# A change to a kernel

A Trainium2 kernel in Tile. Each change is traced through the code before it is run; then its result is given, and at the end why.

## The inputs

From the reference program:

~~~python
kernel_name = 'mk_gnn_preln_d1_gnn_r8_719f78'
~~~

The reference program's inputs, by name, type and shape:

~~~text
x: float32 [12500, 128]
src: int32 [212500]
dst: int32 [212500]
edge_attr_128: float32 [212500, 128]
edge_weight1: float32 [212500, 1]
L0_gnn_Wq: float32 [128, 128]
L0_gnn_bq: float32 [128]
L0_gnn_Wk: float32 [128, 128]
L0_gnn_bk: float32 [128]
L0_gnn_Wv: float32 [128, 128]
L0_gnn_bv: float32 [128]
L0_gnn_Wo: float32 [128, 128]
L0_gnn_bo: float32 [128]
L0_gnn_lam: float32 []
~~~

## The kernel

This version passes the check below. Parts that the changes do not touch are left out, as marked.

~~~python
from contextlib import ExitStack
import concourse.bass as bass
import concourse.tile as tile
from concourse import mybir
from concourse._compat import with_exitstack
F32 = mybir.dt.float32
BF = mybir.dt.bfloat16
I32 = mybir.dt.int32
AF = mybir.ActivationFunctionType
ALU = mybir.AluOpType
AX = mybir.AxisListType
PSUM = bass.MemoryType.PSUM
DRAM = bass.MemoryType.DRAM
HEADS = 8
DIM = 16
SCALE = 0.25
EPS = 1e-5
SLOPE = 0.1
FAR = 1e30
@with_exitstack
def general_path(ctx: ExitStack, tc: tile.TileContext, x, src, dst, edge_attr,
                              edge_weight, Wq, bq, Wk, bk, Wv, bv, Wo, bo, lam, out):
    nc = tc.nc
    N, F = x.shape
    E = src.shape[0]
    P = 128
    NH = -(-N // P)
    NREST = N - (NH - 1) * P
    NPART, NFIN = 14, 7
    assert F == P and NH % NPART == 0 and NH % NFIN == 0
    J = E // P
    EREST = E - J * P
    B = 4
    assert J % B == 0 and 0 < EREST < P
    C = 16
# ... lines 36 to 38 left out
    R = 32
    LOG, ATT, DST = 24, 24, 25
    consts = ctx.enter_context(tc.tile_pool(name="consts", bufs=1))
    dram = ctx.enter_context(tc.tile_pool(name="dram", bufs=1, space=DRAM))
# ... lines 43 to 45 left out
    jp = consts.tile([P, P], I32, name="jp")
    nc.gpsimd.iota(jp, pattern=[[1, P]], base=0, channel_multiplier=-1)
    ident = consts.tile([P, P], F32, name="ident")
    nc.vector.tensor_scalar(ident, jp, 0.0, None, op0=ALU.is_equal)
# ... lines 50 to 52 left out
    nc.vector.tensor_scalar(ident_hi, ident, float(P), None, op0=ALU.mult)
    earlier = consts.tile([P, P], F32, name="earlier")
    nc.vector.tensor_scalar(earlier, jp, 0.0, None, op0=ALU.is_lt)
    later = consts.tile([P, P], F32, name="later")
    nc.vector.tensor_scalar(later, jp, 0.0, None, op0=ALU.is_gt)
    slots = consts.tile([P, P], BF, name="slots")
    nc.gpsimd.iota(slots, pattern=[[1, P]], base=0, channel_multiplier=0,
                   allow_small_or_imprecise_dtypes=True)
# ... lines 61 to 72 left out
    for lo in range(0, NH, NPART):
# ... lines 74 to 87 left out
    with tc.tile_pool(name="wload", bufs=2) as wload, \
            tc.tile_pool(name="wps", bufs=2, space=PSUM) as wps:
        for w, to in ((Wq, wqv[:, 0, :]), (Wv, wqv[:, 1, :]), (Wk, wk), (Wo, wo)):
# ... lines 91 to 95 left out
    edges = tc.alloc_tile_pool(name="edges", bufs=1)
# ... lines 97 to 101 left out
    att = edges.tile([P, J + 1], F32, name="att")
# ... lines 103 to 105 left out
    with tc.tile_pool(name="prep", bufs=1) as prep:
        nc.vector.memset(dst_i[:, J:], 0)
        per_edge(dst, dst_i)
        part = prep.tile([P, J + 1], I32, name="part")
# ... lines 110 to 112 left out
        part = prep.tile([P, J + 1], I32, name="part2")
        nc.vector.tensor_single_scalar(part, dst_i, 7, op=ALU.logical_shift_right)
        nc.vector.tensor_copy(hi_b, part)
        per_edge(src, src_i)
        weight = prep.tile([P, J + 1], F32, name="weight")
# ... lines 118 to 122 left out
        blank = prep.tile([P, C * R], F32, name="blank")
# ... lines 124 to 135 left out
    with tc.tile_pool(name="node", bufs=2) as node, \
            tc.tile_pool(name="node_ps", bufs=2, space=PSUM) as node_ps, \
            tc.tile_pool(name="hist", bufs=4) as hist, \
            tc.tile_pool(name="hist_ps", bufs=1, space=PSUM) as hist_ps:
        for lo in range(0, NH, NPART):
# ... lines 141 to 172 left out
        upto = hist.tile([P, NH], F32, name="upto", bufs=1)
        nc.vector.tensor_tensor_scan(upto, degree, zeros, 0.0, op0=ALU.add, op1=ALU.add)
        before_ps = hist_ps.tile([P, 1], F32, name="before_ps")
        nc.tensor.matmul(before_ps, later, upto[:, NH - 1:NH], start=True, stop=True)
        before = hist.tile([P, 1], F32, name="before", bufs=1)
        nc.vector.tensor_copy(before, before_ps)
        nc.vector.tensor_scalar(end, upto, before, None, op0=ALU.add)
        nc.vector.tensor_sub(start, end, degree)
    def to_rows(pool, at, shape, name):
# ... lines 182 to 192 left out
    with tc.tile_pool(name="work", bufs=3) as work, \
            tc.tile_pool(name="tables", bufs=3) as tables, \
            tc.tile_pool(name="edge_ps", bufs=1, space=PSUM) as edge_ps:
        whole = edge_attr[:J * P, :].rearrange("(p j) f -> p j f", p=P)
        table = start
        for j, nb, p in groups:
# ... lines 199 to 225 left out
            at = work.tile([P, 2, B], F32, name="at")
# ... lines 227 to 230 left out
                same = work.tile([P, P], F32, name="same", bufs=2)
# ... lines 232 to 256 left out
            line = work.tile([P, B, R], F32, name="line")
# ... lines 258 to 270 left out
    W = 512
    NB = W // P
    lists = ordered.rearrange("(g s e c) r -> s e g (c r)", g=4, s=NS, e=P)
    kept = states.rearrange("(g s e c) r -> s e g c r", g=4, s=NS, e=P)
    with tc.tile_pool(name="scan", bufs=2) as scan, \
            tc.tile_pool(name="scan_ps", bufs=2, space=PSUM) as scan_ps, \
            tc.tile_pool(name="back_ps", bufs=2, space=PSUM) as back_ps:
        last_d, last_m, last_den, last_num = None, None, None, None
        for s in range(NS):
            ls = scan.tile([P, 4, C, R], F32, name="ls", bufs=3)
            nc.sync.dma_start(ls.rearrange("p g c r -> p g (c r)"), lists[s])
            for c0 in range(0, C, NB):
                logit = scan.tile([P, NB, 4 * R], F32, name="logit")
                weight = scan.tile([P, NB, 4 * R], F32, name="weight")
# ... lines 285 to 289 left out
                l_ps = scan_ps.tile([P, W], F32, name="l_ps")
# ... lines 291 to 308 left out
                far = scan.tile([P, W], F32, name="far")
# ... lines 310 to 314 left out
                keep = scan.tile([P, W], F32, name="keep")
# ... lines 316 to 319 left out
                ew = scan.tile([P, W], F32, name="ew")
                nc.vector.tensor_mul(ew, e, a_ps)
                den = scan.tile([P, W], F32, name="den")
                num = scan.tile([P, W], F32, name="num")
# ... lines 324 to 338 left out
    with tc.tile_pool(name="ends", bufs=1) as ends, \
            tc.tile_pool(name="fin", bufs=2) as fin, \
            tc.tile_pool(name="fin_ps", bufs=2, space=PSUM) as fin_ps:
# ... lines 342 to 344 left out
        some = ends.tile([P, NH], F32, name="some")
        nc.vector.tensor_scalar(some, degree, 0.0, None, op0=ALU.is_gt)
# ... lines 347 to 355 left out
        rows = to_rows(ends, spot, [P, 4, NH], "rows")
        for lo in range(0, NH, NFIN):
            st = fin.tile([P, NFIN, 4, 3 * R], F32, name="st", bufs=3)
# ... lines 359 to 363 left out
            part = slice(lo, lo + NFIN)
# ... lines 365 to 373 left out
            sums = fin.tile([P, 2, NFIN, LOG], F32, name="sums")
# ... lines 375 to 394 left out
            nc.vector.tensor_mul(h.rearrange("p n (h d) -> p (n h) d", d=DIM),
                                 v_sb[:, part, :].rearrange("p n (h d) -> p (n h) d", d=DIM),
                                 score.rearrange("p n h -> p (n h)")[:, :, None]
                                 .to_broadcast([P, NFIN * HEADS, DIM]))
            y = fin.tile([P, NFIN, F], F32, name="y")
            for i in range(0, NFIN, B):
                nb = min(B, NFIN - i)
                h_ps = fin_ps.tile([P, B, P], F32, name="h_ps")
                for b in range(nb):
                    nc.tensor.transpose(h_ps[:, b, :], h[:, i + b, :], ident)
                hT = fin.tile([P, B, P], F32, name="hT")
                nc.scalar.copy(hT[:, :nb], h_ps[:, :nb])
# ... lines 407 to 410 left out
                o = fin.tile([P, B, F], F32, name="o")
                nc.scalar.copy(o[:, :nb], o_ps[:, :nb])
                nc.vector.scalar_tensor_tensor(o[:, :nb], o[:, :nb], SLOPE, o[:, :nb], op0=ALU.mult,
# ... lines 414 to 420 left out
def ordered_path(ctx: ExitStack, tc: tile.TileContext, flag, x, src, dst, edge_attr, edge_weight,
                 Wq, bq, Wk, bk, Wv, bv, Wo, bo, lam, out):
    nc = tc.nc
    N, F = x.shape
    E = src.shape[0]
    P = 128
    NI = -(-N // P)
    NP = P * NI
    BE, JN = 512, 4
    NB = -(-E // BE)
    S = 5
    T = (NB + S - 1) // S
    G = T - 1
    RB = 4
    RW = NB // RB
    RC = RB * BE
    EL = E - (NB - 1) * BE
    assert S * G + 1 == NB and NB % RB == 0 and EL % JN == 0
    W = 42
# ... lines 440 to 445 stand in the diff
    LAST = N // 2 - (NU - 1) * P
    assert NI % 2 == 0 and NU % CU == 0 and N % 2 == 0 and 96 <= LAST < P
# ... lines 448 to 455 stand in the diff
        return t + 2 if len(of) == 1 and t < T else None
    dram = ctx.enter_context(tc.tile_pool(name="dram", bufs=1, space=DRAM))
# ... lines 458 to 466 stand in the diff
    ident = consts.tile([P, P], F32, name="ident")
    nc.vector.tensor_scalar(ident, jp, 0.0, None, op0=ALU.is_equal)
    third = consts.tile([P, 1], F32, name="third")
    threes = consts.tile([P, W], F32, name="threes")
    nc.gpsimd.iota(threes, pattern=[[3, W]], base=0, channel_multiplier=-1,
                   allow_small_or_imprecise_dtypes=True)
    nc.vector.tensor_scalar(threes, threes, 0.0, None, op0=ALU.is_le)
    nc.vector.tensor_reduce(third, threes, AX.X, ALU.add)
    before = consts.tile([P, 1], F32, name="before")
# ... lines 476 to 490 stand in the diff
    b3 = consts.tile([3, 3, F], BF, name="b3")
    bv3, bk3, bo3 = [b3[:, i, None, :].to_broadcast([3, JN, F]) for i in range(3)]
# ... lines 493 to 501 stand in the diff
    for to in ends_t:
# ... lines 503 to 508 stand in the diff
    load = edges.enter_context(tc.tile_pool(name="load", bufs=2))
    pinned = {}
    def pin(inst):
        engine = str(inst.ins.engine)
        if engine in pinned:
            tc.add_manual_dep(inst.ins, pinned[engine], mybir.DependencyInfo(
                mybir.DependencyClass.NoSync, mybir.DependencyReason.DATA), reason="in order")
        pinned[engine] = inst.ins.name
        return inst
    def rows_in(to, t, q):
        top, cut = (RW - 1) * RC, 96
        pin(q.dma_start(to[0:cut, :], t[:cut * RC].rearrange("(r c) -> r c", c=RC)))
        pin(q.dma_start(to[cut:RW - 1, :], t[cut * RC:top].rearrange("(r c) -> r c", c=RC)))
        pin(q.dma_start(to[RW - 1:RW, :E - top], t[None, top:E]))
    qqs, st, eas, behind, base_v = {}, {}, {}, {}, {}
    def block_rows(t):
        lo = t if t < G else t - 1
        return lo, slice(0, S * G) if t < G else slice(1, S * G + 1)
    def fetch(t):
        if t >= T:
            return
        at, part = block_rows(t)
# ... lines 531 to 543 stand in the diff
        win = st[t]["win"] = load.tile([K3, S, F], BF, name="win")
        for s in range(S):
            pin(nc.sync.dma_start(win[:, s, :], q3_table[bass.ds(base_v[t][s] * 3, K3), :]))
    def fetch_edges(g):
        if g < S * T:
            ea = load.tile([P, JN * F], F32, name="ea", bufs=EA)
            b0 = (g % S * G + g // S) * BE
            n = min(BE, E - b0)
            if n < BE:
# ... lines 553 to 556 left out
    def gather(g):
        if g < S * T:
            qq = gath.tile([P, JN, 2, F], F32, name="qq")
            for j in range(JN):
                rows = pin(nc.gpsimd.indirect_dma_start(
                    out=qq[:, j, 0, :], out_offset=None, in_=q_table,
                    in_offset=bass.IndirectOffsetOnAxis(
                        ap=src_i[:, g % S * G + g // S, j:j + 1], axis=0)))
                if (g - LOOK, j) in behind:
                    tc.add_manual_dep(rows.ins, behind[g - LOOK, j], mybir.DependencyInfo(
# ... lines 567 to 569 left out
    def units(t, lo, n, c):
        return t[lo * 2 * P:(lo + n) * 2 * P, :].rearrange("(u p k) c -> p u (k c)", p=P, k=2)
    def nodes_in(to, lo, n, q):
        to = to.rearrange("p (u k) f -> p u (k f)", k=2)
# ... lines 574 to 578 left out
        pin(q.dma_start(to[:, :full, :], units(x, lo, full, F)))
    with tc.tile_pool(name="prep", bufs=1) as prep, \
            tc.tile_pool(name="node", bufs=2) as node, \
            tc.tile_pool(name="prep_ps", bufs=2, space=PSUM) as prep_ps, \
            tc.tile_pool(name="node_ps", bufs=3, space=PSUM) as node_ps:
        lam_sb = prep.tile([RW, 1], F32, name="lam_sb")
        pin(nc.sync.dma_start(lam_sb, lam[None, :].to_broadcast([RW, 1])))
        w_in = prep.tile([P, 4, F], F32, name="w_in")
        pin(nc.sync.dma_start(w_in[:, 0, :], Wq))
        src_r = prep.tile([RW, RC], I32, name="src_r", tag="step")
        nc.gpsimd.memset(src_r[96:, :], 0)
        weight = prep.tile([RW, RC], F32, name="weight")
        nc.gpsimd.memset(weight[96:, :], 1.0)
        dst_r = prep.tile([RW, RC + 2], I32, name="dst_r")
        nc.gpsimd.memset(dst_r[96:, :], N)
        nc.gpsimd.memset(dst_r[:, 0:1], -1)
        xq = prep.tile([P, NI, F], F32, name="xq")
        LOADS = [0, 2, 4] + list(range(CU, NU + 1, CU))
        for lo, hi in zip(LOADS, LOADS[1:]):
            nodes_in(xq[:, 2 * lo:2 * hi, :], lo, hi - lo, nc.sync)
            if lo == 0:
                pin(nc.sync.dma_start(bq_all, bq[None, :].to_broadcast([P, F])))
        rows_in(src_r, src, nc.sync)
        rows_in(weight, edge_weight.rearrange("e o -> (e o)"), nc.sync)
        rows_in(dst_r[:, 1:RC + 1], dst, nc.sync)
        pin(nc.gpsimd.dma_start(dst_r[1:, 0:1], dst[RC - 1:(RW - 1) * RC:RC, None]))
        pin(nc.gpsimd.dma_start(dst_r[:RW - 1, RC + 1:], dst[RC:(RW - 1) * RC + 1:RC, None]))
        b_row = prep.tile([1, 3, F], F32, name="b_row")
        for i, b in enumerate((bv, bk, bo)):
            pin(nc.sync.dma_start(b_row[:, i, :], b[None, :]))
        due = prep.tile([1, T, S], F32, name="due")
        nc.gpsimd.iota(due, pattern=[[RATE, T], [START, S]], base=0, channel_multiplier=0,
# ... lines 611 to 619 stand in the diff
        pin(nc.sync.dma_start(tops[:, T - 1:, S - 1:S], dst[None, E - 1:E, None]))
        for i, w in enumerate((Wv, Wk, Wo)):
            pin(nc.gpsimd.dma_start(w_in[:, i + 1, :], w))
        lam_v = nc.values_load(lam_sb[0:1, 0:1].bitcast(I32))
        with tc.If(lam_v != 0x3F800000):
            nc.gpsimd.tensor_tensor(weight, weight, lam_sb.to_broadcast([RW, RC]), op=ALU.pow)
        def show():
            of = prep.tile([K4, JN, S, W], F32, name="of_f", tag="of", bufs=2)
            nc.gpsimd.iota(of, pattern=[[1, JN], [JN, S], [0, W]], base=1, channel_multiplier=-1,
                           allow_small_or_imprecise_dtypes=True)
            nc.vector.tensor_scalar(shows, of, 0.0, -1.0, op0=ALU.is_equal, op1=ALU.mult)
            nc.gpsimd.iota(of[0:1], pattern=[[0, JN], [0, S], [1, W]], base=1, channel_multiplier=0,
                           allow_small_or_imprecise_dtypes=True)
            nc.vector.tensor_copy(shows[0:1], of[0:1])
        show()
        def turn_edges(of, to, which=range(RB)):
            cols = of.rearrange("r (a p j) -> r a j p", a=RB, j=JN)
            for a in which:
                t_ps = prep_ps.tile([P, JN, RW], F32, name="t_ps")
                for j in range(JN):
                    pin(nc.tensor.transpose(t_ps[:, j, :], cols[:, a, j, :], ident[:RW, :RW]))
                pin(nc.vector.tensor_copy(to[:, a:NB:RB, :], t_ps.rearrange("p j r -> p r j")))
        dst_f = dst_r.bitcast(F32)
# ... lines 643 to 670 stand in the diff
            base_c = prep.tile([RW, RB], F32, name="base_c")
            pin(nc.vector.tensor_copy(base_c, dst_f[:, 1:RC + 1:BE]))
            for a in range(RB):
                part = rel[:, a * BE:(a + 1) * BE]
                pin(nc.vector.tensor_scalar(part, part, base_c[:, a:a + 1], 1.0, op0=ALU.subtract,
                                            op1=ALU.add))
            rel_b = got["rel_b"] = of_tile().rearrange("r (a e) -> r a e", a=RB)
# ... lines 678 to 699 stand in the diff
            pin(nc.scalar.copy(to, w_ps))
        def turn_ws():
            for i, to in ((1, wv), (2, wk), (3, wo)):
                turn_w(i, to)
        def biases():
            terms = prep.tile([1, 3, 3, F], BF, name="terms", tag="terms")
            rest = prep.tile([1, 3, F], F32, name="rest")
            pin(nc.vector.tensor_copy(terms[:, 0], b_row))
            pin(nc.vector.tensor_sub(rest, b_row, terms[:, 0]))
            pin(nc.vector.tensor_copy(terms[:, 1], rest))
            pin(nc.vector.tensor_sub(terms[:, 2], rest, terms[:, 1]))
            for i in range(3):
                pin(nc.sync.dma_start(b3[i:i + 1], terms[:, i]))
        def statistics(lo, hi):
# ... lines 714 to 722 left out
            pin(nc.vector.scalar_tensor_tensor(apart, apart, F / 4.0, apart, op0=ALU.mult,
                                               op1=ALU.mult))
            pin(nc.vector.tensor_add(sq, sq, apart))
            return lo, hi, total, sq
        def scale(lo, hi, total, sq):
            of = inv[:, lo:hi]
            pin(nc.scalar.activation(of, sq, AF.Sqrt, bias=eps, scale=1.0 / F))
            pin(nc.vector.reciprocal(of, of))
            pin(nc.vector.scalar_tensor_tensor(shift[:, lo:hi], total, -0.5, of, op0=ALU.mult,
                                               op1=ALU.mult))
        GN = -(-NI // JN)
# ... lines 734 to 736 left out
        def rectify(g):
            for i in tiles_of(g):
                pin(nc.scalar.activation(xq[:, i, :], xq[:, i, :], AF.Relu, bias=shift[:, i:i + 1],
                                         scale=inv[:, i:i + 1]))
# ... lines 741 to 759 left out
        def terms_q(g):
            if g < GN:
# ... lines 762 to 765 left out
                pin(nc.scalar.copy(q3[:, :, 0, :], q))
                pin(nc.vector.tensor_sub(q, q, q3[:, :, 0, :]))
            if g > 0:
# ... lines 769 to 771 left out
                pin(nc.scalar.copy(q3[:, :, 1, :], q))
# ... lines 773 to 781 left out
        def measure(upto):
            while parts and parts[0][0] < (upto + 1) * JN:
                measured.append(statistics(*parts.pop(0)))
        def ready(upto):
            while measured and measured[0][0] < (upto + 1) * JN:
                scale(*measured.pop(0))
        measure(1)
        ready(1)
        for g in range(-2, GN):
            if g + 2 < GN:
                rectify(g + 2)
            if 0 <= g + 1 < GN:
# ... lines 794 to 799 left out
                side[g]()
            if 9 <= g < 9 + AHEAD:
                fetch_edges(g - 9)
        for g in range(LOOK):
            gather(g)
        edges_4()
        for g in range(GN + 1):
# ... lines 807 to 816 stand in the diff
        nc.vector.tensor_scalar(found[:, 0:1], found[:, 0:1], 0.0, None, op0=ALU.is_lt)
        base_f = prep.tile([1, T, S], F32, name="base_f", tag="terms")
# ... lines 819 to 824 stand in the diff
        halo = prep.tile([1, 8], F32, name="halo")
        nc.vector.tensor_tensor(halo[:, 1:S], base_f[:, 0, 1:S], base_f[:, 1, 1:S], op=ALU.is_equal)
        nc.vector.tensor_reduce(found[:, 2:3], halo[:, 1:S], AX.X, ALU.max)
        nc.vector.tensor_sub(halo[:, 0:S - 2], base_f[:, 1, 2:S], base_f[:, 0, 1:S - 1])
        nc.vector.tensor_scalar(halo[:, 0:S - 2], halo[:, 0:S - 2], float(W) - 0.5, None, op0=ALU.is_lt)
        nc.vector.tensor_reduce(found[:, 3:4], halo[:, 0:S - 2], AX.X, ALU.max)
        far = top_f
        nc.vector.tensor_sub(far, base_f, due)
        nc.vector.tensor_reduce(found[:, 4:5], far, AX.XY, ALU.min)
# ... lines 834 to 842 stand in the diff
        if u < NU - 1:
            pin(nc.sync.dma_start(to, units(x, u, 1, F)[:, 0, :]))
        else:
            pin(nc.gpsimd.memset(to[96:, :], 0.0))
            pin(nc.sync.dma_start(to[:LAST, :],
                                  x[u * UN:, :].rearrange("(p k) f -> p (k f)", k=2)))
    class Nodes:
        def __init__(self, of):
            self.of = of
            self.n = 2 * len(of)
            self.h = self.hT = None
        def load_x(self, to=None):
            self.x = fin.tile([P, JN, F], F32, name="x_in", bufs=5) if to is None else to
# ... lines 856 to 872 stand in the diff
            for b in range(lo, min(hi, self.n)):
                n = 2 * self.of[b // 2] + b % 2
                pin(nc.scalar.activation(self.h[:, b, :], self.x[:, b, :], AF.Relu,
                                         bias=shift[:, n:n + 1], scale=inv[:, n:n + 1]))
        def add_sums(self):
            for ab, more in self.more:
# ... lines 879 to 885 stand in the diff
            score = self.score = fin.tile([P, JN, HEADS], F32, name="score")
            pin(nc.vector.tensor_add(score[:, :n], num[:, :, 0:HEADS], num[:, :, HEADS:2 * HEADS]))
            pin(nc.vector.tensor_add(score[:, :n], score[:, :n], num[:, :, 2 * HEADS:]))
        def turn(self, to):
            for b in range(self.n):
                pin(nc.tensor.transpose(to[:, b, :], self.h[:, b, :], ident))
            if self.hT is None:
                self.hT = fin.tile([P, JN, P], F32, name="hT")
            pin(nc.scalar.copy(self.hT[:, :self.n], to[:, :self.n]))
# ... lines 895 to 902 left out
        def weigh(self, to):
            pin(nc.vector.tensor_mul(
# ... lines 905 to 907 left out
                .to_broadcast([P, self.n * HEADS, DIM])))
        def project_o(self, to):
# ... lines 910 to 913 left out
            pin(nc.scalar.activation(o, to[:, :n], AF.Copy, scale=SLOPE))
# ... lines 915 to 919 left out
        def store(self):
            for i, u in enumerate(self.of):
                y = self.x[:, 2 * i:2 * i + 2, :].rearrange("p k f -> p (k f)")
                if u < NU - 1:
                    pin(nc.sync.dma_start(units(out, u, 1, F)[:, 0, :], y))
                else:
                    pin(nc.sync.dma_start(out[u * UN:, :].rearrange("(p k) f -> p (k f)", k=2),
                                          y[:LAST, :]))
    pairs, todo = {}, sorted((stored_at(u), u) for u in range(NU) if stored_at(u) is not None)
    for t in range(0, T - 1, 2):
        if len(todo) > 1 and todo[1][0] <= t:
            pairs[t] = Nodes([todo.pop(0)[1], todo.pop(0)[1]])
    rest = [u for _, u in todo] + [u for u in range(NU) if stored_at(u) is None]
    rest = [Nodes(rest[i:i + 2]) for i in range(0, len(rest), 2)]
    with tc.tile_pool(name="work", bufs=2) as work, \
            tc.tile_pool(name="scan", bufs=2) as scan, \
            tc.tile_pool(name="ps", bufs=1, space=PSUM) as ps:
        ks, eTs, qds, ohs, lTs = {}, {}, {}, {}, {}
        end = S * T
        def one_hots(g):
            if g < end:
                oh = ohs[g] = work.tile([K3, BE], BF, name="oh", bufs=5)
                d = st[g // S]["relb"][:, g % S, :]
                pin(nc.scalar.activation(d, d, AF.Abs, bias=before[:K3]))
                pin(nc.scalar.activation(oh, d, AF.Relu, bias=1.0, scale=-1.0))
        def turn(g):
            eT_ps = ps.tile([P, JN, P], F32, name="eT_ps", bufs=1)
            for j in range(JN):
                pin(nc.tensor.transpose(eT_ps[:, j, :], eas[g][:, j * F:(j + 1) * F], ident))
            eT = work.tile([P, JN, P], F32, name="eT", bufs=3)
            pin(nc.scalar.copy(eT, eT_ps))
            eTs[g] = eT
            del eas[g]
        def project(g):
# ... lines 954 to 959 left out
            del eTs[g]
        def spread_q(g):
            s, d = g % S, st[g // S]
            qd_ps = ps.tile([P, JN, F], F32, name="qd_ps", bufs=2)
            for j in range(JN):
                pin(nc.tensor.matmul(qd_ps[:, j, :], ohs[g][:, j * P:(j + 1) * P],
                                     d["win"][:, s, :], start=(j == 0), stop=(j == JN - 1)))
            pin(nc.scalar.copy(qqs[g][:, :, 1, :], qd_ps))
            qds[g] = qd_ps
            del ohs[g]
        def logits(g):
            s, t = g % S, g // S
            if s == 0:
                lTs[t] = scan.tile([P, JN, S, H3], F32, name="lT")
            prod = work.tile([P, JN, 3, F], F32, name="prod")
            pin(nc.vector.tensor_mul(prod[:, :, 2, :], qqs[g][:, :, 0, :], qds[g]))
            pin(nc.vector.tensor_mul(prod[:, :, 0:2, :], qqs[g],
                                     ks[g][:, :, None, :].to_broadcast([P, JN, 2, F])))
            pin(nc.vector.tensor_reduce(lTs[t][:, :, s, :],
                                        prod.rearrange("p j i (h d) -> p j (i h) d", d=DIM), AX.X,
                                        ALU.add))
            del ks[g], qds[g], qqs[g]
        last = {}
# ... lines 983 to 1040 stand in the diff
            for i in range(0, JN, 2):
                d = small([P, 2, S, W], "d_ps")
                pin(nc.tensor.matmul(d.rearrange("p j s w -> p (j s w)"), ends_t[t % 2],
                                     shows[:, i:i + 2].rearrange("k j s w -> k (j s w)"),
# ... lines 1045 to 1059 stand in the diff
            w_ps = small([3 * W, 2, 3, 2 * H3], "w_ps")
            for i, (lo, _) in enumerate(trios):
                for j in range(JN):
                    pin(nc.tensor.matmul(w_ps[:, i].rearrange("p s c -> p (s c)"),
                                         d["sel"][:, j, lo:lo + 3, :].rearrange("p s w -> p (s w)"),
                                         d["back"][:, j, lo:lo + 3].rearrange("p s i c -> p (s i c)"),
                                         start=(i == 0 and j == 0), stop=(i == 1 and j == JN - 1)))
            rows = work.tile([3 * W, 2, 3, 2 * H3], F32, name="rows")
            pin(nc.scalar.copy(rows, w_ps))
            d["rows"] = rows
# ... lines 1070 to 1078 stand in the diff
                f(t)
        def nodes_before(t, s):
            new, old = pairs.get(t - t % 2), pairs.get(t - t % 2 - 2)
            if new and t % 2 == 1 and s == 4:
                new.project_v(small([P, JN, F], "node_ps"))
            if old and t % 2 == 0 and s == 4:
                old.project_o(small([P, JN, F], "node_ps"))
        def nodes_between(t, s):
            new, old = pairs.get(t - t % 2), pairs.get(t - t % 2 - 2)
            even = t % 2 == 0
            if new and even and s == 0:
                new.load_sums()
# ... lines 1091 to 1097 left out
            if new and not even and s == 1:
                new.turn(small([P, JN, P], "node_ps"))
            if new and not even and s == 4:
                new.weigh(new.held)
            if old and even and s == (1 if t < T else 2):
                old.turn(small([P, JN, P], "node_ps"))
# ... lines 1104 to 1106 left out
                old.store()
        starts, holds = (0, 1, 3, 4, 6), ("eT_ps", "k_ps", "k_ps", "qd_ps", "qd_ps")
        assert len(rest) <= len(starts)
        late, turned = {}, {2: (0, 1), 5: (2, 3), 7: (4,)}
        def spare():
            return gath.tile([P, JN, 2, F], F32, name="qq").rearrange("p j i f -> p (j i f)")
        def halves():
            return spare().rearrange("p (i j f) -> i p j f", i=2, j=JN)
# ... lines 1115 to 1122 stand in the diff
                    of.load_x(to)
                if at == begin + 2:
                    of.normalize(0, 4)
                if at == (begin + 3 if r < 4 else LOOK + 3):
                    of.hT = late[r]
                    of.turn(small([P, JN, P], "node_ps"))
                if at == LOOK + (3, 4, 7, 7, 7)[r]:
                    of.held = ps.tile([P, JN, F], F32, name=holds[r], bufs=1 if r == 0 else 2)
# ... lines 1131 to 1142 left out
        for g in range(end + 2 * S):
            s, t = g % S, g // S
            nodes_before(t, s)
            if g < end:
                gather(g + LOOK)
# ... lines 1148 to 1150 left out
                behind[g + 1, 0] = pinned[products]
                project(g + 1)
                behind[g + 1, 1] = pinned[products]
            if g + 2 < end:
                turn(g + 2)
                behind[g + 1, 2] = pinned[products]
            if g < end:
                logits(g)
# ... lines 1159 to 1177 stand in the diff
            begin_rest(g - (end - LOOK))
# ... lines 1179 to 1189 stand in the diff
            if r < len(rest):
                rest[r].scores()
                rest[r].weigh(rest[r].held)
            if 0 <= r - 1 < len(rest):
                rest[r - 1].turn(small([P, JN, P], "node_ps"))
            if 0 <= r - 2:
                rest[r - 2].project_o(small([P, JN, F], "node_ps"))
                rest[r - 2].add_x(nc.gpsimd)
                rest[r - 2].store()
@with_exitstack
def kernel_body(ctx: ExitStack, tc: tile.TileContext, x, src, dst, edge_attr,
                              edge_weight, Wq, bq, Wk, bk, Wv, bv, Wo, bo, lam, out):
    nc = tc.nc
    given = (x, src, dst, edge_attr, edge_weight, Wq, bq, Wk, bk, Wv, bv, Wo, bo, lam, out)
    flags = ctx.enter_context(tc.tile_pool(name="flags", bufs=1))
    flag = flags.tile([1, 1], I32, name="flag")
    ordered_path(tc, flag, *given)
    other = nc.values_load(flag[0:1, 0:1], min_val=0, max_val=1)
    with tc.If(other != 0):
        general_path(tc, *given)
_INS = ['x', 'src', 'dst', 'edge_attr_128', 'edge_weight1', 'L0_gnn_Wq', 'L0_gnn_bq', 'L0_gnn_Wk',
        'L0_gnn_bk', 'L0_gnn_Wv', 'L0_gnn_bv', 'L0_gnn_Wo', 'L0_gnn_bo', 'L0_gnn_lam']
_OUTS = [((12500, 128), 'float32')]
def kernel(**inputs):
# ... lines 1214 to 1220 left out
    for name in _INS:
        a = _np.ascontiguousarray(inputs[name])
        arrays[f"in_{name}_dram"] = a
        args.append(nc.dram_tensor(f"in_{name}_dram", a.shape, _mybir.dt.from_np(a.dtype), kind="ExternalInput").ap())
    for i, (shape, dtype) in enumerate(_OUTS):
        dt = _mybir.dt.from_np(_np.dtype(dtype))
        args.append(nc.dram_tensor(f"out_{i}_dram", shape, dt, kind="ExternalOutput").ap())
# ... lines 1228 to 1230 left out
    got = tuple(r.results[0][f"out_{i}_dram"] for i in range(len(_OUTS)))
    return got[0]
~~~

## The check

Each version is built for the chip and then run in the instruction-level simulator with its race detector on. The run must end, and the outputs must be finite and agree with the reference within bounds. A version can fail by a data race, a semaphore race, a deadlock, NaN or inf, wrong values, a read of memory that it has not written, or a refusal by the build. The simulator fills memory that was never written with NaN and refuses most reads of bytes that still belong to an earlier tile. Tile gives a tile its slot at its first write; tiles of one tag take their slots in the order in which the code first writes them, while other ready work may be reordered; a deadlock over slots is found when the kernel is built.

## Change 1, to the kernel above

~~~diff
--- before.py
+++ after.py
@@ -440,6 +440,7 @@
     K3 = 3 * W
     H3 = 3 * HEADS
     R = S * H3
+    HEAD = 64
     NU, CU = NI // 2, 7
     CH = 2 * CU
     UN = 2 * P
@@ -448,8 +449,8 @@
     START, RATE, NEAR = round(G * BE * N / E), BE * N // E, 90
     def parts_of(u):
         return [s for s in range(S)
-                if (s == 0 or START * s + RATE - NEAR < UN * (u + 1))
-                and (s == S - 1 or UN * u < START * (s + 1) + RATE + NEAR)]
+                if (s == 0 or START * s - NEAR < UN * (u + 1))
+                and (s == S - 1 or UN * u <= START * (s + 1) + NEAR)]
     def stored_at(u):
         of = parts_of(u)
         t = -(-(UN * (u + 1) + NEAR - START * of[0]) // RATE)
@@ -458,9 +459,8 @@
     q_table = dram.tile([NP, F], F32, name="q_table")
     q3_table = dram.tile([3 * NP, F], BF, name="q3_table")
     rel_d = dram.tile([NB, BE], BF, name="rel_d")
-    ends_d = dram.tile([NB, JN, P], BF, name="ends_d")
-    fa_d = dram.tile([NB, 4, BE], BF, name="fa_d")
-    sums = [dram.tile([NP, 2 * H3], F32, name=f"sums{i}") for i in range(S)]
+    far_d = dram.tile([NB * BE + JN], BF, name="far_d")
+    sums = [dram.tile([NP, 2, 2 * H3], F32, name=f"sums{i}") for i in range(S)]
     consts = ctx.enter_context(tc.tile_pool(name="consts", bufs=1))
     jp = consts.tile([P, P], I32, name="jp")
     nc.gpsimd.iota(jp, pattern=[[1, P]], base=0, channel_multiplier=-1)
@@ -476,15 +476,6 @@
     nc.vector.tensor_scalar(before, third, -1.0, None, op0=ALU.mult)
     ones3 = consts.tile([3, P], BF, name="ones3")
     nc.vector.memset(ones3, 1.0)
-    spread = consts.tile([4 * S, 2, R], BF, name="spread")
-    mine = consts.tile([4 * S, S, H3], F32, name="mine")
-    nc.gpsimd.iota(mine, pattern=[[4, S], [0, H3]], base=0, channel_multiplier=-1,
-                   allow_small_or_imprecise_dtypes=True)
-    mine = mine.rearrange("p s c -> p (s c)")
-    nc.vector.tensor_scalar(spread[:, 0, :], mine, 0.0, None, op0=ALU.is_equal)
-    nc.vector.tensor_scalar(mine, mine, 2.0, None, op0=ALU.add)
-    nc.vector.tensor_tensor(mine, mine, mine, op=ALU.mult)
-    nc.vector.tensor_scalar(spread[:, 1, :], mine, 1.5, None, op0=ALU.is_le)
     eps = consts.tile([P, 1], F32, name="eps")
     nc.vector.memset(eps, EPS)
     wq, wv, wk, wo = [consts.tile([P, F], F32, name=n) for n in ("wq", "wv", "wk", "wo")]
@@ -493,9 +484,10 @@
     bq_all = consts.tile([P, F], F32, name="bq_all")
     inv = consts.tile([P, NI], F32, name="inv")
     shift = consts.tile([P, NI], F32, name="shift")
-    blank = consts.tile([P, 2 * 2 * H3], F32, name="blank")
+    blank = jp.bitcast(F32)[:, :2 * 2 * H3]
     nc.vector.memset(blank, 0.0)
     src_i = consts.tile([P, NB, JN], I32, name="src_i")
+    att_t = consts.tile([P, NB, JN], F32, name="att_t")
     K4 = 1 + S * JN
     shows = consts.tile([K4, JN, S, W], BF, name="shows")
     ends_t = [consts.tile([K4, P], BF, name=f"ends_t{i}") for i in range(2)]
@@ -503,6 +495,7 @@
         nc.vector.memset(to[0:1, :], 1.0)
     bases = consts.tile([1, T, S], I32, name="bases")
     tops = consts.tile([1, T, S], I32, name="tops")
+    heads = consts.tile([1, T, S], I32, name="heads")
     LOOK, QQ, AHEAD, EA = 9, 11, 6, 7
     edges = ctx.enter_context(ExitStack())
     gath = edges.enter_context(tc.tile_pool(name="gath", bufs=QQ))
@@ -531,13 +524,15 @@
         relb = load.tile([K3, S, BE], BF, name="relb")
         pin(nc.sync.dma_start(relb, rel_d[part].rearrange("(s b) e -> s b e", b=G)
                               [None, :, at, :].to_broadcast([K3, S, BE])))
-        fa = load.tile([4 * S, BE], BF, name="fa", bufs=4)
+        far = load.tile([R, BE + 1], BF, name="far", bufs=4)
         for s in range(S):
-            pin(nc.sync.dma_start(fa[4 * s:4 * s + 4], fa_d[s * G + t]))
+            lo = (s * G + t) * BE
+            pin(nc.sync.dma_start(far[s * H3:(s + 1) * H3, :],
+                                  far_d[None, lo:lo + BE + 1].to_broadcast([H3, BE + 1])))
         _, base_v[t] = nc.values_load_multi_w_load_instructions(
             bases[0:1, t, 0:S], engines=[mybir.EngineType.SP], min_val=0, max_val=N - 1,
             skip_runtime_bounds_check_because="the indices of nodes are below N")
-        st[t] = dict(relb=relb, fa=fa)
+        st[t] = dict(relb=relb, far=far)
     def fetch_rows(t):
         if t >= T:
             return
@@ -611,9 +606,13 @@
                        allow_small_or_imprecise_dtypes=True)
         nc.vector.memset(bases, 0)
         nc.vector.memset(tops, 0)
+        nc.vector.memset(heads, N)
         for s in range(S):
             at = s * G * BE
             pin(nc.sync.dma_start(bases[:, :, s:s + 1], dst[None, at:at + G * BE + 1:BE, None]))
+            n = min(T, (E - at - HEAD) // BE + 1)
+            pin(nc.sync.dma_start(heads[:, :n, s:s + 1],
+                                  dst[None, at + HEAD - 1:at + (n - 1) * BE + HEAD:BE, None]))
             n = min(T, (E - at) // BE)
             pin(nc.sync.dma_start(tops[:, :n, s:s + 1],
                                   dst[None, at + BE - 1:at + (n - 1) * BE + BE:BE, None]))
@@ -643,28 +642,17 @@
         src_f = src_r.bitcast(F32)
         rel = dst_f[:, 1:RC + 1]
         got = {}
-        def fa_out(c, of):
-            pin(nc.sync.dma_start(fa_d.rearrange("(r a) c e -> c r a e", a=RB)[c],
-                                  of.rearrange("r (a e) -> r a e", a=RB)))
         def of_tile():
             return prep.tile([P, RC], BF, name="of", bufs=2)[:RW]
         def edges_0():
             pin(nc.gpsimd.tensor_copy(src_f, src_r))
-            got["weights"] = [of_tile(), of_tile()]
-            for of in got["weights"]:
-                pin(nc.gpsimd.tensor_copy(of, weight))
-                pin(nc.gpsimd.tensor_sub(weight, weight, of))
             pin(nc.gpsimd.tensor_copy(dst_f, dst_r))
         def edges_1():
             turn_edges(src_f, src_i)
             step = got["step"] = prep.tile([RW, RC + 1], F32, name="step", tag="step")
             pin(nc.gpsimd.tensor_sub(step, dst_f[:, 1:], dst_f[:, :RC + 1]))
         def edges_2():
-            for c, of in enumerate(got["weights"]):
-                fa_out(c + 1, of)
-            of = of_tile()
-            pin(nc.gpsimd.tensor_copy(of, weight))
-            fa_out(3, of)
+            turn_edges(weight, att_t)
         def edges_3():
             of = got["cuts"] = of_tile()
             pin(nc.gpsimd.tensor_scalar(of, got["step"][:, :RC], 0.0, -FAR, op0=ALU.is_gt, op1=ALU.mult))
@@ -678,22 +666,12 @@
             pin(nc.gpsimd.tensor_copy(rel_b.rearrange("r a (j p) -> r a j p", j=JN),
                                       rel.rearrange("r (a p j) -> r a j p", a=RB, j=JN)))
         def edges_4():
-            fa_out(0, got["cuts"])
+            pin(nc.sync.dma_start(far_d[:NB * BE].rearrange("(r c) -> r c", c=RC), got["cuts"]))
+            pin(nc.sync.dma_start(far_d[None, NB * BE:], got["cuts"][0:1, 0:JN]))
             pin(nc.sync.dma_start(rel_d.rearrange("(r a) e -> r a e", a=RB), got["rel_b"]))
-        def edges_5(i):
-            step = got["step"]
-            last = step[:, 1:]
-            if i == 0:
-                bad = got["bad"] = prep.tile([RW, 1], F32, name="bad")
-                pin(nc.vector.tensor_reduce(bad, step[:, :RC], AX.X, ALU.min))
-            elif i == 1:
-                pin(nc.vector.scalar_tensor_tensor(last, last, 0.0, rel, op0=ALU.is_gt,
-                                                   op1=ALU.mult))
-            elif i == 2:
-                ends = of_tile().rearrange("r (a e) -> r a e", a=RB)
-                pin(nc.vector.tensor_copy(ends.rearrange("r a (j p) -> r a j p", j=JN),
-                                          last.rearrange("r (a p j) -> r a j p", a=RB, j=JN)))
-                pin(nc.sync.dma_start(ends_d.rearrange("(r a) j p -> r a (j p)", a=RB), ends))
+        def edges_5():
+            bad = got["bad"] = prep.tile([RW, 1], F32, name="bad")
+            pin(nc.vector.tensor_reduce(bad, got["step"][:, :RC], AX.X, ALU.min))
         def turn_w(i, to):
             w_ps = prep_ps.tile([P, F], F32, name="t_ps")
             pin(nc.tensor.transpose(w_ps, w_in[:, i, :], ident))
@@ -807,10 +785,10 @@
             terms_q(g)
             if g == 3:
                 fetch(0)
-            if g % 3 == 2:
-                edges_5(g // 3)
+            if g == 2:
+                edges_5()
         bad = got["bad"]
-        found = prep.tile([1, 7], F32, name="found")
+        found = prep.tile([1, 8], F32, name="found")
         bad_ps = prep_ps.tile([1, P], F32, name="t_ps")
         pin(nc.tensor.transpose(bad_ps[:, :RW], bad, ident[:RW, :RW]))
         nc.vector.tensor_reduce(found[:, 0:1], bad_ps[:, :RW], AX.X, ALU.min)
@@ -819,6 +797,11 @@
         pin(nc.vector.tensor_copy(base_f, bases))
         top_f = tops.bitcast(F32)
         pin(nc.vector.tensor_copy(top_f, tops))
+        head_f = heads.bitcast(F32)
+        pin(nc.vector.tensor_copy(head_f, heads))
+        nc.vector.tensor_sub(head_f[:, 1:], head_f[:, 1:], top_f[:, :T - 1])
+        nc.vector.tensor_reduce(found[:, 6:7], head_f[:, 1:].rearrange("o t s -> o (t s)"), AX.X, ALU.min)
+        nc.vector.tensor_scalar(found[:, 6:7], found[:, 6:7], 0.5, None, op0=ALU.is_lt)
         nc.vector.tensor_sub(top_f, top_f, base_f)
         nc.vector.tensor_reduce(found[:, 1:2], top_f.rearrange("o t s -> o (t s)"), AX.X, ALU.max)
         nc.vector.tensor_scalar(found[:, 1:2], found[:, 1:2], float(W) - 0.5, None, op0=ALU.is_gt)
@@ -834,9 +817,8 @@
         nc.vector.tensor_scalar(found[:, 4:5], found[:, 4:5], -float(NEAR), None, op0=ALU.is_lt)
         nc.vector.tensor_reduce(found[:, 5:6], far[:, 0:2], AX.XY, ALU.max)
         nc.vector.tensor_scalar(found[:, 5:6], found[:, 5:6], float(NEAR), None, op0=ALU.is_gt)
-        nc.vector.tensor_reduce(found[:, 6:7], found[:, 0:6], AX.X, ALU.max)
-        nc.vector.tensor_copy(flag, found[:, 6:7])
-    assert GN // 3 >= 3
+        nc.vector.tensor_reduce(found[:, 7:8], found[:, 0:7], AX.X, ALU.max)
+        nc.vector.tensor_copy(flag, found[:, 7:8])
     fin = ctx.enter_context(tc.tile_pool(name="fin", bufs=2))
     def unit_in(to, u):
         to = to.rearrange("p k f -> p (k f)")
@@ -856,17 +838,17 @@
             for i, u in enumerate(self.of):
                 unit_in(self.x[:, 2 * i:2 * i + 2, :], u)
         def load_sums(self, to=None, more=None):
-            self.ab = fin.tile([P, JN, 2 * H3], F32, name="ab", bufs=3) if to is None else to
+            self.ab = fin.tile([P, JN, 2, 2 * H3], F32, name="ab", bufs=3) if to is None else to
             self.more = []
             for i, u in enumerate(self.of):
                 both = slice(2 * i, 2 * i + 2)
                 of = parts_of(u)
-                pin(nc.sync.dma_start(self.ab[:, both, :], units(sums[of[0]], u, 1, 2 * H3)
-                                      [:, 0, :].rearrange("p (k c) -> p k c", k=2)))
+                def rows(s):
+                    return (sums[s][u * UN:(u + 1) * UN].rearrange("(p k) i c -> p k (i c)", p=P))
+                pin(nc.sync.dma_start(self.ab[:, both].rearrange("p k i c -> p k (i c)"), rows(of[0])))
                 if len(of) > 1:
-                    pin(nc.scalar.dma_start(more[:, both, :], units(sums[of[1]], u, 1, 2 * H3)
-                                            [:, 0, :].rearrange("p (k c) -> p k c", k=2)))
-                    self.more.append((self.ab[:, both, :], more[:, both, :]))
+                    pin(nc.scalar.dma_start(more[:, both].rearrange("p k i c -> p k (i c)"), rows(of[1])))
+                    self.more.append((self.ab[:, both], more[:, both]))
         def normalize(self, lo, hi):
             if lo == 0 and self.h is None:
                 self.h = fin.tile([P, JN, F], F32, name="h", bufs=4)
@@ -879,7 +861,8 @@
                 pin(nc.gpsimd.tensor_add(ab, ab, more))
         def scores(self):
             n = self.n
-            den, num = self.ab[:, :n, 0:H3], self.ab[:, :n, H3:]
+            pin(nc.vector.tensor_add(self.ab[:, :n, 0, :], self.ab[:, :n, 0, :], self.ab[:, :n, 1, :]))
+            den, num = self.ab[:, :n, 0, 0:H3], self.ab[:, :n, 0, H3:]
             pin(nc.vector.tensor_scalar(den, den, 1e-30, None, op0=ALU.max))
             pin(nc.vector.reciprocal(den, den))
             pin(nc.vector.tensor_mul(num, num, den))
@@ -983,58 +966,49 @@
         def small(shape, name):
             return ps.tile(shape, F32, name=name, tag="small", bufs=3)
         def turn_logits(t):
-            l_ps = small([R, JN, P], "l_ps")
+            l_ps = small([R, P, JN], "l_ps")
             for j in range(JN):
-                pin(nc.tensor.transpose(l_ps[:, j, :], lTs[t][:, j].rearrange("p s c -> p (s c)"),
+                pin(nc.tensor.transpose(l_ps[:, :, j], lTs[t][:, j].rearrange("p s c -> p (s c)"),
                                         ident))
-            l = scan.tile([R, BE + 1], F32, name="l")
-            if t == 0:
-                nc.vector.memset(l[:, 0:1], 0.0)
-            else:
-                pin(nc.scalar.copy(l[:, 0:1], last["l"]))
-            pin(nc.scalar.copy(l[:, 1:].rearrange("r (p j) -> r j p", j=JN), l_ps))
-            far_ps = small([R, BE], "far_ps")
-            pin(nc.tensor.matmul(far_ps, spread[:, 0, :], st[t]["fa"], start=True, stop=True))
-            last["l"] = l[:, BE:]
-            st[t].update(l=l, far=far_ps)
-            del lTs[t]
-        def scan_max(t):
+            st[t]["l"] = l_ps
+        def scan_on(t):
             d = st[t]
-            u = scan.tile([R, BE], F32, name="u")
-            pin(nc.vector.tensor_tensor_scan(u, d["l"][:, :BE], d["far"], last.get("u", -FAR),
-                                             op0=ALU.max, op1=ALU.add))
-            gap = scan.tile([R, BE], F32, name="gap")
-            pin(nc.vector.tensor_sub(gap, u, d["l"][:, 1:]))
+            u = d["u"] = scan.tile([R, BE], F32, name="u", bufs=3)
+            pin(nc.vector.tensor_tensor_scan(u, d["far"][:, :BE], d["l"].rearrange("r p j -> r (p j)"),
+                                             last.get("u", -FAR), op0=ALU.add, op1=ALU.max))
             last["u"] = u[:, BE - 1:]
-            d["gap"] = gap
+            if t > 0:
+                head = st[t - 1]["head"] = scan.tile([R, HEAD], F32, name="head")
+                pin(nc.vector.tensor_tensor_scan(head[:, ::-1], d["far"][:, HEAD:0:-1],
+                                                 u[:, HEAD - 1::-1], -FAR, op0=ALU.add, op1=ALU.max))
+        def scan_back(t):
+            d = st[t]
+            m = d["m"] = scan.tile([R, BE], F32, name="m")
+            pin(nc.vector.tensor_tensor_scan(m[:, ::-1], d["far"][:, BE:0:-1], d["u"][:, ::-1],
+                                             d["head"][:, 0:1] if t < T - 1 else -FAR,
+                                             op0=ALU.add, op1=ALU.max))
+        def turn_max(t):
+            d = st[t]
+            m_ps = d["mT"] = small([P, JN, R], "m_ps")
+            for j in range(JN):
+                pin(nc.tensor.transpose(m_ps[:, j, :], d["m"][:, j:BE:JN], ident[:R, :R]))
         def powers(t):
             d = st[t]
-            up = scan.tile([R, BE], F32, name="up")
-            down = scan.tile([R, BE], F32, name="down")
-            att_ps = small([R, BE], "att_ps")
-            pin(nc.tensor.matmul(att_ps, spread[:, 1, :], d["fa"], start=True, stop=True))
-            pin(nc.scalar.activation(up, d["gap"], AF.Relu))
-            pin(nc.scalar.activation(down, d["gap"], AF.Relu, scale=-1.0))
-            e = up
-            keep = small([R, BE], "keep")
-            pin(nc.scalar.activation(e, up, AF.Exp, scale=-SCALE))
-            pin(nc.scalar.activation(keep, down, AF.Exp, scale=-SCALE))
-            d.update(e=e, keep=keep, att=att_ps)
-        def scan_sums(t):
-            d = st[t]
-            ew = scan.tile([R, BE], F32, name="ew")
-            pin(nc.vector.tensor_mul(ew, d["e"], d["att"]))
-            d["nd"] = []
-            for i, of in enumerate((d["e"], ew)):
-                to = scan.tile([R, BE], F32, name=f"sum{i}")
-                pin(nc.vector.tensor_tensor_scan(to, d["keep"], of, last.get(i, 0.0), op0=ALU.mult,
-                                                 op1=ALU.add))
-                last[i] = to[:, BE - 1:]
-                d["nd"].append(to)
+            back = d["back"] = work.tile([P, JN, S, 2, H3], F32, name="back")
+            e = back[:, :, :, 0, :]
+            pin(nc.vector.tensor_sub(e, lTs[t], d["mT"].rearrange("p j (s c) -> p j s c", s=S)))
+            pin(nc.scalar.activation(e, e, AF.Exp, scale=SCALE))
+            del lTs[t]
+        def weigh_powers(t):
+            at, part = block_rows(t)
+            att = att_t[:, part, :].rearrange("p (s b) j -> p j s b", b=G)[:, :, :, at:at + 1]
+            back = st[t]["back"]
+            pin(nc.vector.tensor_mul(back[:, :, :, 1, :], back[:, :, :, 0, :],
+                                     att.to_broadcast([P, JN, S, H3])))
         def select(t):
             at, part = block_rows(t)
             ends = ends_t[t % 2]
-            pin(nc.sync.dma_start(ends[1:, :], ends_d[part].rearrange("(s b) j p -> s b j p", b=G)
+            pin(nc.sync.dma_start(ends[1:, :], rel_d[part].rearrange("(s b) (j p) -> s b j p", b=G, j=JN)
                                   [:, at, :, :]))
         def show_ends(t):
             sel = st[t]["sel"] = work.tile([P, JN, S, W], F32, name="sel")
@@ -1045,15 +1019,6 @@
                                      start=True, stop=True))
                 pin(nc.scalar.activation(sel[:, i:i + 2], d, AF.Abs))
             pin(nc.scalar.activation(sel, sel, AF.Relu, bias=1.0, scale=-1.0))
-        def turn_sums(t):
-            d = st[t]
-            back = work.tile([P, JN, S, 2, H3], F32, name="back")
-            for i in range(2):
-                b_ps = small([P, JN, R], "b_ps")
-                for j in range(JN):
-                    pin(nc.tensor.transpose(b_ps[:, j, :], d["nd"][i][:, j:BE:JN], ident[:R, :R]))
-                pin(nc.scalar.copy(back[:, :, :, i, :], b_ps.rearrange("p j (s c) -> p j s c", s=S)))
-            d["back"] = back
         trios = [(0, (0, 1, 2)), (S - 3, (1, 2))]
         def to_rows(t):
             d = st[t]
@@ -1070,9 +1035,12 @@
         def put_rows(t):
             for i, (lo, own) in enumerate(trios):
                 for k in own:
-                    if lo + k == 0 or t > 0:
-                        pin(nc.sync.dma_start(sums[lo + k][bass.ds(base_v[t][lo + k], W), :],
-                                              st[t]["rows"][k * W:(k + 1) * W, i, k, :]))
+                    s = lo + k
+                    first = 1 if t == 0 and s > 0 else 0
+                    upto = 1 if t == T - 1 and s < S - 1 else W
+                    pin(nc.sync.dma_start(
+                        sums[s][first:NP][bass.ds(base_v[t][s], upto - first), t % 2, :],
+                        st[t]["rows"][k * W + first:k * W + upto, i, k, :]))
             del st[t], base_v[t]
         def later(f, t):
             if 0 <= t < T:
@@ -1115,8 +1083,6 @@
         def begin_rest(at):
             if at in turned:
                 late.update(zip(turned[at], halves()))
-            if at in (LOOK - 1, LOOK):
-                late[at - LOOK] = spare()
             for r, (of, begin) in enumerate(zip(rest, starts)):
                 if at == begin:
                     to, of.h = halves()
@@ -1159,19 +1125,20 @@
             one_hots(g + 3)
             if s == 0:
                 later(turn_logits, t - 1)
-                later(turn_sums, t - 2)
+                later(scan_on, t - 1)
+                later(select, t - 2)
             elif s == 1:
-                later(scan_max, t - 1)
+                later(scan_back, t - 2)
             elif s == 2:
-                later(powers, t - 1)
-                later(to_rows, t - 2)
+                later(turn_max, t - 2)
+                later(powers, t - 2)
             elif s == 3:
-                later(select, t - 1)
-                later(scan_sums, t - 1)
+                later(show_ends, t - 2)
+                later(weigh_powers, t - 2)
                 fetch(t + 2)
                 fetch_rows(t + 2)
             else:
-                later(show_ends, t - 1)
+                later(to_rows, t - 2)
                 later(put_rows, t - 2)
             behind[g + 1, 3] = pinned[products]
             nodes_between(t, s)
@@ -1179,11 +1146,12 @@
             if g < S:
                 of = [u for u in range(NU) if g in parts_of(u)]
                 pin(nc.scalar.dma_start(
-                    units(sums[g], of[0], len(of), 2 * H3),
-                    blank[:, None, :].to_broadcast([P, len(of), 2 * 2 * H3])))
+                    sums[g][of[0] * UN:(of[0] + len(of)) * UN].rearrange(
+                        "(u p k) i c -> p u k (i c)", p=P, k=2),
+                    blank[:, None, None, :].to_broadcast([P, len(of), 2, 2 * 2 * H3])))
+        ends_ab = [scan.tile([P, len(rest), JN, 2, 2 * H3], F32, name=f"ends_ab{i}", bufs=1) for i in range(2)]
         for r, of in enumerate(rest):
-            of.load_sums(*[late[k][:, r * JN * 2 * H3:(r + 1) * JN * 2 * H3].rearrange(
-                "p (j c) -> p j c", j=JN) for k in (-1, 0)])
+            of.load_sums(*[to[:, r] for to in ends_ab])
         for of in rest:
             of.add_sums()
         for r in range(len(rest) + 2):
~~~

### Trace

1. Hunks in order.
- Constants: `HEAD = 64`; both bounds of `parts_of` move.
- DRAM: `ends_d` and `fa_d` go, `far_d` of NB*BE+JN bf16 comes, and `sums` rows become [2, 48].
- Consts: `spread` and `mine` go, `blank` becomes a view of `jp`, `att_t` and `heads` are new.
- `fetch`: tag `far` [120, 513], bufs=4, five broadcast DMAs.
- Prep: DMAs into `heads`, `turn_edges(weight, att_t)`, `far_d` written in `edges_4`, `edges_5` reduced to `bad`, `found` has 8 columns.
- Nodes: `ab` is [P, 4, 2, 48]; `scores` adds the two halves.
- Scan stage: `turn_logits` keeps only PSUM `l_ps`; `scan_on`, `scan_back`, `turn_max`, `powers` and `weigh_powers` replace the old chain; `select` reads `rel_d`; `turn_sums` goes.
- `put_rows` writes half `t % 2`; the rest nodes use `ends_ab`; the main loop has a new schedule.

2. Sizes. N = 12500 gives NI = 98, NU = 49, NP = 12544. The asserts (RW above 96, NB = 5G+1, NB % 4 == 0) suit E = 212500: NB = 416, G = 83, T = 84, RW = 104, RC = 2048, with 20 edges in the last block. The findings below hardly depend on that E. H3 = 24, R = 120, K3 = 126.

3. `blank = jp.bitcast(F32)[:, :2 * 2 * H3]` takes 96 of 128 columns. Does the memset destroy `jp` before `ident` reads it? The `tensor_scalar(ident, jp, ...)` precedes it in program order, and it is the same tile, so the write is ordered after the read. The width 96 equals (i c) = 2*48 in the blanking DMA. That DMA covers `of[0]*UN` up to at most 49*256 = 12544 rows, which is inside NP.

4. `far_d`: does the 513-column read run past the end? The largest lo is (4*83+83)*512 = 415*512; the end is 416*512+1, and the tensor has 416*512+4. The tail element comes from `got["cuts"][0:1, 0:JN]`, written in `edges_4`. `fetch(0)` comes at g == 3 of the later loop, after `edges_4()`. Closed. The `of` tag with bufs=2 now serves only `cuts` and `rel_b`, fewer than before.

5. `heads`: for s = 4, n = min(84, (42516-64)//512+1) = 83. The slice from at+63 to at+82*512+64 in steps of 512 has 83 elements, matching. Entry 83 keeps N from the memset, so its difference to `tops` stays at least 1. `found[:, 6:7]` is written before the final max over 0:7. Closed.

6. Algebra of the scans. Forward: u = max(u + far, l), with far = -1e30 at the start of a node. Backward: m[511] = max(head + far[512], u[511]); `far[:, BE:0:-1]` has 512 elements, and `far[:, HEAD:0:-1]` and `u[:, HEAD - 1::-1]` have 64 each. `head` of block t is made by `scan_on(t+1)` at step s = 0 of period t+2; `scan_back(t)` follows at s = 1. `scan_on` has one PSUM input (`l`) and one from SBUF, which agrees with the limit of one PSUM tensor input for VectorE in the Trainium skill, "PSUM — Partial Sum Buffer". Closed.

7. `put_rows`: the dynamic start is at most 12499. With first = 1 the view has 12543 rows and ds takes 41, ending at 12540. With first = 0 it ends at 12541 of 12544. For a node spanning blocks t and t+1 the two parts go to different halves, and `scores` adds them. The first row of section s > 0 at t = 0 is skipped, and the halo block of section s-1 writes it with upto = 1. Closed.

8. Lifetime of `far`: tile t is last read by `scan_back(t)` at period t+2, s = 1. Tile t+4 is fetched at period t+2, s = 3. Four slots suffice.

9. Lifetime of `u` (bufs=3): u[t] is written at period t+1, s = 0 and last read by `scan_back(t)` at period t+2, s = 1. u[t+3] is written at period t+4. Closed.

10. Lifetime of `lT`. The allocation lies outside the diff: `lTs[t] = scan.tile([P, JN, S, H3], F32, name="lT")`, in the pool `tc.tile_pool(name="scan", bufs=2)`. So there are two slots. Before, the last reader was `turn_logits(t)` at period t+1, s = 0, and `del lTs[t]` stood there. Now `powers` reads it: `pin(nc.vector.tensor_sub(e, lTs[t], d["mT"]...))`, called as `later(powers, t - 2)` at s == 2. Are two slots still enough?
 - g = 0: `logits(0)` writes lT[0], slot 0.
 - g = 5: `logits(5)` writes lT[1], slot 1; `turn_logits(0)` reads lT[0], which is not its last read.
 - g = 10: `logits(10)` has s == 0, asks for lT[2], and its `tensor_reduce` is the first write. This needs the slot of lT[0].
 - g = 12: `powers(0)` reads lT[0] for the last time.

11. Could the scheduler place `powers(0)` ahead of `logits(10)`? Both vector instructions are wrapped in `pin`, and `pin` calls `tc.add_manual_dep(inst.ins, pinned[engine], ...)` on the previous pinned instruction of the same engine. The chain on VectorE runs from the `tensor_reduce` of `logits(10)` through `logits(11)` and `logits(12)` to the `tensor_sub` of `powers(0)`. So the subtraction must follow the reduction, while the reduction needs the slot that only the subtraction frees. That is a closed cycle. It needs no timing condition and occurs at the third period.

12. Could the flag branch or a changed `bufs` avoid it? `ordered_path` is always built, and neither the `lT` line nor the `scan` pool line is in the diff. The left-out lines near the loop head do not alter those two lines. A middle trip, g = 5(t+2), repeats the conflict.

13. Remaining tiles. `back` in `work` (bufs=2) is made at period t+2, s = 2 and read by `to_rows(t)` at s = 4, so it closes. `m_ps` is written and consumed at s = 2 under the tag `small` with three slots. `select` and `show_ends` of one t run at s = 0 and s = 3. `ends_ab` adds 2*5*4*96*4 = 15360 bytes per partition, against the removed `l`, `gap`, `up`, `down`, `ew`, `sum0` and `sum1`, each about 2 KiB times two slots, so the growth is not positive.

14. Ranking. The addressing, the bounds and the algebra close. The single certain fault is the `lT` tag: three tiles are alive (t, t+1, t+2) on two slots, with the vector order fixed by `pin`. Building the kernel should find a deadlock over slots before any value is computed.

Verdict before the run: it deadlocks (chance of passing: 4 in 100).

### Result

The version deadlocked.

~~~text
DeadlockException: Deadlock detected!
Tile lT_1838 (needed by I-1842, InstTensorReduce from kernel.py::961) is waiting for a slot of tag 'lT' (without tag= or offset=, a tile's tag is its name) of pool 'scan' (bufs=2); all of that tag's slots are held by lT_1364, lT_1600.
Tile qd_ps_1914 (needed by I-1915, InstMatmult from kernel.py::948) is waiting for a slot of tag 'qd_ps' (without tag= or offset=, a tile's tag is its name) of pool 'ps' (bufs=2); all of that tag's slots are held by qd_ps_1819, qd_ps_1871.
Tile far_2000 (needed by I-2001, InstDMACopy from kernel.py::530) is waiting for a slot of tag 'far' (without tag= or offset=, a tile's tag is its name) of pool 'load' (bufs=4); all of that tag's slots are held by far_1074, far_1272, far_1500, far_1740.
If the tiles on a line above must be live at the same time, raise bufs= for their tag or give some of them another tag.
  line 1196, in kernel: with _tile.TileContext(nc) as tc:
~~~

## Trying a fix

Steps 10 and 11 found this. `lT_1838`, wanted by the `tensor_reduce` I-1842, is lT[2]; `lT_1364` and `lT_1600` are lT[0] and lT[1], held for `powers`. The `qd_ps` and `far` lines are followers. The tag needs three slots, because `powers` must read the logits that late.

~~~diff
--- before.py
+++ after.py
@@ -954,5 +954,5 @@
             s, t = g % S, g // S
             if s == 0:
-                lTs[t] = scan.tile([P, JN, S, H3], F32, name="lT")
+                lTs[t] = scan.tile([P, JN, S, H3], F32, name="lT", bufs=3)
             prod = work.tile([P, JN, 3, F], F32, name="prod")
             pin(nc.vector.tensor_mul(prod[:, :, 2, :], qqs[g][:, :, 0, :], qds[g]))
~~~

With three slots lT[t+3] is first written at period t+3, after `powers(t)` at period t+2, s = 2, so the VectorE order holds no cycle. `far` and `qd_ps` then free themselves as in steps 8 and 13. The new slot costs 4*5*24*4 = 1920 bytes per partition beside the 15360 of `ends_ab`, `att_t` and `heads`; running out of SBUF is the main risk, then a value fault that the deadlock hid. Chance of passing: 80 in 100.

The patched version was refused by the build.

~~~text
ValueError: Unable to balance aps with more than 3 dims for APs sums0_65 and jp_73 with shapes [128, 11, 2, 96] and [128, 11, 2, 96]; aps [[192, 128], [24576, 11], [96, 2], [1, 96]] and [[128, 128], [0, 11], [0, 2], [1, 96]]
  Generated at kernel.py:1148
  line 1196, in kernel: with _tile.TileContext(nc) as tc:
~~~

### A second try, on top of the first

The run shows the slot deadlock gone; a fault it hid now shows. The message names `sums0` and `jp`, the tile under `blank`, in the blanking `pin(nc.scalar.dma_start(...))`. Both sides have shape [128, 11, 2, 96], and the balancer takes at most 3 dims. On the `sums0` side a step of 96 with count 2 continues the run of 96 and would merge. On the source side that dim has step 0, since change 1 repeats the 96 columns of `blank` for k, so four dims remain. Before, `blank` was 192 wide and needed three. `jp` has only 128 columns, so the view cannot be 192 wide. Either a separate tile comes back or k leaves the pattern. One DMA per k keeps the reuse of `jp` and takes no SBUF.

~~~diff
--- before.py
+++ after.py
@@ -1146,8 +1146,9 @@
             if g < S:
                 of = [u for u in range(NU) if g in parts_of(u)]
-                pin(nc.scalar.dma_start(
-                    sums[g][of[0] * UN:(of[0] + len(of)) * UN].rearrange(
-                        "(u p k) i c -> p u k (i c)", p=P, k=2),
-                    blank[:, None, None, :].to_broadcast([P, len(of), 2, 2 * 2 * H3])))
+                for k in range(2):
+                    pin(nc.scalar.dma_start(
+                        sums[g][of[0] * UN:(of[0] + len(of)) * UN].rearrange(
+                            "(u p k) i c -> p u k (i c)", p=P, k=2)[:, :, k, :],
+                        blank[:, None, :].to_broadcast([P, len(of), 2 * 2 * H3])))
         ends_ab = [scan.tile([P, len(rest), JN, 2, 2 * H3], F32, name=f"ends_ab{i}", bufs=1) for i in range(2)]
         for r, of in enumerate(rest):
~~~

Each DMA now has [128, 11, 96] on both sides: three dims, as many as the old blanking DMA had. The two values of k cover all rows once, so no byte stays unwritten. Five more DMAs join the scalar order, and their writes still precede `put_rows` in program order. The other new DMAs have three dims or fewer. What remains is a value or race fault that the build errors hid. Chance of passing: 82 in 100.

The patched version passed the check.

The last run confirms both hunks for the check; the run of the first try already showed the deadlock gone, and the patched version was not run on a chip. The patch cures the fault. It gives up 1920 bytes per partition and the single blanking DMA per section; a separate zero tile 192 wide would keep one. "`blank` was 192 wide" is false: it was 96 wide, and the change doubled the rows of `sums`. "Each DMA now has [128, 11, 96]" is shown for `sums0` alone. Step 13 does not treat `qd_ps`.

## Why change 1 failed

A tag may not have more tiles awaiting their last read than slots, in the order that `pin` fixes; the rule rests on the code and the message. Two slots sufficed before, because `turn_logits(t)` at g = 5(t+1) read each tile before tile t+2 was first written at g = 5(t+2). With the later reader, three suffice: tile 3 comes at g = 15, after g = 12, and the runs bear this out.

The second fault is of another kind: both sides of a DMA must be balanced within three dims. The source was 96 wide before the change too, but then a node pair filled 96 elements of `sums`, so k and c made one run. With the doubled rows a pair fills 192, and repeating the 96 columns leaves a step of 0 that cannot merge.

On a chip. The build stops while the instructions are being ordered, so no program exists and nothing reaches a chip.

The trace in hindsight. The forecast was right, and steps 10 and 11 decided it.

Step 14 is false where it calls the `lT` tag "the single certain fault". The blanking DMA was refused by the build as soon as the deadlock was gone. Step 3 checked its width of 96 and its rows, but not how many dims the repeated source leaves.

Step 13 is false: "so the growth is not positive". It leaves out the third `u` slot (2048), `m` (4096), `head` (512), `ab` (2304), `att_t` (6656) and `heads` (1680). With `ends_ab` at 15360 that makes 32656 bytes, against 30024 removed (28680 of scan tiles, plus `blank` 384, `spread` 480, `mine` 480), a growth of 2632 before padding, not counting the 8 bytes that the four slots of `far` gain over those of `fa`.

Step 4 is false where it says that the tag `of` "now serves only `cuts` and `rel_b`". The tile `of_f` in `show()` is also made with `tag="of", bufs=2`. The tag still serves fewer tiles than before, so the slip does not touch the verdict.

Step 2 lists "RW above 96" among the asserts, but no printed assert states it; it is the slices that start at row 96, such as `src_r[96:, :]`, that call for it. The verdict does not depend on this.

That sum and parts of steps 2, 4 and 5 rest on the given E = 212500; the five rest nodes are assumed, the assert giving only an upper limit. The patched version settles the doubts about space and bounds for the check, with the blanking DMA of step 3 split in two.

To carry over. When a change moves the last reader of a rotating tile to a later stage of a software pipeline, recount how many tiles of that tag are first written before that read in the pinned engine order, and compare the count with `bufs`. When it widens the rows that a DMA fills from a repeated source, count the dims that remain on both sides.
